# A change to a kernel

A Trainium2 kernel in raw Bass. Each change is traced through the code before it is run; then its result is given, and at the end why.

## The inputs

From the reference program:

~~~python
kernel_name = 'mk_dlrm_tower_d1_rec_r8_782db6'
~~~

The reference program's inputs, by name, type and shape:

~~~text
dense_ctx: float32 [2048, 16]
ids: int32 [2048, 32]
tbl_0: float32 [125000, 64]
tbl_1: float32 [1000, 64]
tbl_2: float32 [1000, 64]
tbl_3: float32 [1250, 64]
tbl_4: float32 [12500, 64]
tbl_5: float32 [1000, 64]
tbl_6: float32 [1250, 64]
tbl_7: float32 [12500, 64]
tbl_8: float32 [1250, 64]
tbl_9: float32 [1000, 64]
tbl_10: float32 [12500, 64]
tbl_11: float32 [1250, 64]
tbl_12: float32 [125000, 64]
tbl_13: float32 [125000, 64]
tbl_14: float32 [12500, 64]
tbl_15: float32 [12500, 64]
tbl_16: float32 [1000, 64]
tbl_17: float32 [12500, 64]
tbl_18: float32 [1000, 64]
tbl_19: float32 [1250, 64]
tbl_20: float32 [1000, 64]
tbl_21: float32 [12500, 64]
tbl_22: float32 [12500, 64]
tbl_23: float32 [1250, 64]
tbl_24: float32 [1000, 64]
tbl_25: float32 [1250, 64]
tbl_26: float32 [1000, 64]
tbl_27: float32 [1000, 64]
tbl_28: float32 [1000, 64]
tbl_29: float32 [1250, 64]
tbl_30: float32 [1000, 64]
tbl_31: float32 [1250, 64]
W_top1: float32 [544, 512]
b_top1: float32 [512]
W_top2: float32 [512, 256]
b_top2: float32 [256]
W_top3: float32 [256, 1]
L0_rec_kernels: float32 [496, 64, 64]
~~~

## The kernel

This version passes the check below.

~~~python
from contextlib import ExitStack
import concourse.bass as bass
from concourse import mybir
B, F, D = 2048, 32, 64
DENSE, H1, H2 = 16, 512, 256
P = 128
NQ = 4
QB = B // NQ
TILES = QB // P
STAGES = F // 2
GATHERS = 2 * TILES
GR = 4
IN_FLIGHT = 4
PR = 7
MR = 3
def pair_index(i, j):
    return i * F - i * (i + 1) // 2 + j - i - 1
DOUBLES = []
FIRST = []
for _a in range(STAGES):
    FIRST.append(len(DOUBLES))
    DOUBLES += [(_a, _a, _m, _m) for _m in range(_a)]
    if _a % 2:
        DOUBLES.append((_a - 1, _a, _a - 1, _a))
ND = len(DOUBLES)
GROUP = 4
NG = ND // GROUP
QUADS = ND // 2
GROUPS_OF_BLOCK = 8
NB = NG // GROUPS_OF_BLOCK
SUM_ROWS = F
ZLAST = SUM_ROWS + DENSE
def row_of(quad):
    return quad // (2 * GROUPS_OF_BLOCK), quad % (2 * GROUPS_OF_BLOCK)
K_LOADS = [4, 4, 8] + [16] * 7
K_OF = [n for n, size in enumerate(K_LOADS) for _ in range(size)]
BEFORE, AFTER = {}, {}
def group_of_stage(q, a):
    return min(NG * q - 4 + 2 * a, NG * q + FIRST[a] // GROUP - 1)
for _a in range(STAGES):
    _g = FIRST[_a] // GROUP - (_a > 8)
    BEFORE.setdefault((0, _g), []).append(("x", 0, _a))
for _q in range(1, NQ):
    for _n in range(H1 // P):
        AFTER.setdefault((_q, 1 + 2 * _n), []).append(("h1", _q - 1, _n))
    for _n in range(H2 // P):
        AFTER.setdefault((_q, 9 + 2 * _n), []).append(("h2", _q - 1, _n))
    AFTER.setdefault((_q, 13), []).append(("y", _q - 1, 0))
    for _a in range(STAGES):
        AFTER.setdefault(divmod(group_of_stage(_q, _a), NG), []).append(("x", _q, _a))
    AFTER.setdefault((_q, 28), []).append(("s", _q, 0))
AFTER.setdefault((0, 28), []).insert(0, ("s", 0, 0))
ORDER = [e for q in range(NQ) for g in range(NG) for e in BEFORE.get((q, g), []) + AFTER.get((q, g), [])]
PLACE = {e: n for n, e in enumerate(ORDER)}
def dlrm_tower(nc, ids, tables, kmat, dense_t, w1, b1, w2, b2, w3, out):
    fp32, i32 = mybir.dt.float32, mybir.dt.int32
    ALU = mybir.AluOpType
    ACT = mybir.ActivationFunctionType
    AX = mybir.AxisListType
    ctx = ExitStack()
    with ctx:
        def sb(name, shape, dt=fp32):
            return ctx.enter_context(nc.sbuf_tensor(name, shape, dt))
        def pb(name, shape, dt=fp32):
            return ctx.enter_context(nc.psum_tensor(name, shape, dt))
        def sem(name):
            return ctx.enter_context(nc.semaphore(name))
        k_sb = sb("k_sb", [P, ND, P])
        x_t = sb("x_t", [P, 2, STAGES, QB])
        gathered = sb("gathered", [P, GR, TILES, 2, D])
        prod = sb("prod", [P, PR, 2, QB])
        z_sb = sb("z_sb", [P, NB + 1, QB])
        z_nat = sb("z_nat", [P, 2, TILES, SUM_ROWS])
        w1_sb = sb("w1_sb", [P, NB + 1, H1])
        w2_sb = sb("w2_sb", [P, H1 // P, H2])
        h1_sb = sb("h1_sb", [P, H1 // P, QB])
        h2_sb = sb("h2_sb", [P, H2 // P, QB])
        y_sb = sb("y_sb", [1, QB])
        idx = sb("idx", [P, NQ * F * TILES], i32)
        ident = sb("ident", [P, P])
        sel = sb("sel", [P, 62])
        b1_sb = sb("b1_sb", [P, H1 // P])
        b2_sb = sb("b2_sb", [P, H2 // P])
        w3_sb = sb("w3_sb", [P, H2 // P])
        m_ps = pb("m_ps", [P, MR, 2, QB])
        acc = pb("acc", [P, QB])
        tr = pb("tr", [P, QB])
        zeroed = sem("zeroed")
        consts_ready = sem("consts_ready")
        sel_zeroed = sem("sel_zeroed")
        idx_loaded = sem("idx_loaded")
        k_loaded = [sem(f"k_loaded{n}") for n in range(len(K_LOADS))]
        small_loaded = sem("small_loaded")
        weights_loaded = sem("weights_loaded")
        dense_loaded = sem("dense_loaded")
        gather_landed = [sem(f"gather_landed{r}") for r in range(IN_FLIGHT)]
        tr_filled = sem("tr_filled")
        tr_kept = sem("tr_kept")
        unit_done = sem("unit_done")
        prod_ready = sem("prod_ready")
        reduced = sem("reduced")
        x_summed = sem("x_summed")
        z_kept = sem("z_kept")
        h1_summed = sem("h1_summed")
        h1_ready = sem("h1_ready")
        h2_summed = sem("h2_summed")
        h2_ready = sem("h2_ready")
        y_summed = sem("y_summed")
        y_ready = sem("y_ready")
        y_stored = sem("y_stored")
        LAST = NQ - 1
        def place(what, q, n):
            return PLACE[what, q, n] + 1
        block = ctx.enter_context(nc.Block())
        @block.gpsimd
        def _(pool):
            nc.gpsimd.memset(ident[:], 0.0).then_inc(zeroed, 1)
            pool.wait_ge(zeroed, 1)
            nc.gpsimd.affine_select(out=ident[:], in_=ident[:], compare_op=ALU.not_equal, fill=1.0,
                                    base=0, pattern=[[-1, P]], channel_multiplier=1).then_inc(consts_ready, 1)
            pool.wait_ge(idx_loaded, 16)
            for G in range(NQ * STAGES):
                q, a = divmod(G, STAGES)
                if G >= GR:
                    pool.wait_ge(tr_filled, place("x", *divmod(G - GR, STAGES)))
                    pool.wait_ge(x_summed, G - GR + 1)
                for n in range(GATHERS):
                    t, f = divmod(n, 2)
                    if q:
                        pool.wait_ge(prod_ready, GROUP * (group_of_stage(q, a) - 4) + n)
                    k = G * GATHERS + n
                    if k >= IN_FLIGHT:
                        pool.wait_ge(gather_landed[k % IN_FLIGHT], k // IN_FLIGHT * 16)
                    col = ((q * STAGES + a) * 2 + f) * TILES + t
                    nc.gpsimd.indirect_dma_start(
                        out=gathered[:, G % GR, t, f, :], out_offset=None, in_=tables[2 * (STAGES - 1 - a) + f],
                        in_offset=bass.IndirectOffsetOnAxis(ap=idx[:, col:col + 1], axis=0),
                    ).then_inc(gather_landed[k % IN_FLIGHT], 16)
        @block.sync
        def _(sp):
            sp.dma_start(idx[:], ids).then_inc(idx_loaded, 16)
            at = 0
            for n, size in enumerate(K_LOADS):
                sp.dma_start(k_sb[:, at:at + size, :], kmat[:, at * P:(at + size) * P].rearrange("p (d n) -> p d n", n=P)).then_inc(k_loaded[n], 16)
                at += size
            sp.dma_start(b1_sb[:], b1).then_inc(small_loaded, 16)
            sp.dma_start(b2_sb[:], b2).then_inc(small_loaded, 16)
            sp.dma_start(w3_sb[:], w3).then_inc(small_loaded, 16)
            sp.dma_start(w1_sb[:], w1.rearrange("(k p) n -> p k n", p=P)).then_inc(weights_loaded, 16)
            sp.dma_start(w2_sb[:], w2.rearrange("(k p) n -> p k n", p=P)).then_inc(weights_loaded, 16)
            for q in range(NQ):
                if q:
                    sp.wait_ge(tr_kept, place("h1", q - 1, H1 // P - 1))
                sp.dma_start(z_sb[SUM_ROWS:ZLAST, NB, :], dense_t[:, q * QB:(q + 1) * QB]).then_inc(dense_loaded, 16)
                if q:
                    sp.wait_ge(tr_kept, place("y", q - 1, 0))
                    sp.dma_start(out[:, (q - 1) * QB:q * QB], y_sb[:]).then_inc(y_stored, 16)
            sp.wait_ge(y_ready, 1)
            sp.dma_start(out[:, LAST * QB:NQ * QB], y_sb[:]).then_inc(y_stored, 16)
            sp.wait_ge(y_stored, 16 * NQ)
        @block.scalar
        def _(act):
            def keep_x(q, a):
                act.wait_ge(tr_filled, place("x", q, a))
                if q >= 2 and a == 0:
                    act.wait_ge(prod_ready, (q - 1) * ND)
                    act.wait_ge(reduced, (q - 1) * QUADS)
                nc.scalar.activation(x_t[:, q % 2, a, :], tr[:], ACT.Copy).then_inc(tr_kept, 1)
            def keep_h1(q, n):
                act.wait_ge(tr_filled, place("h1", q, n))
                nc.scalar.activation(h1_sb[:, n, :], tr[:], ACT.Relu, bias=b1_sb[:, n:n + 1]).then_inc(tr_kept, 1)
            def keep_h2(q, n):
                act.wait_ge(tr_filled, place("h2", q, n))
                nc.scalar.activation(h2_sb[:, n, :], tr[:], ACT.Relu, bias=b2_sb[:, n:n + 1]).then_inc(tr_kept, 1)
            def keep_y(q):
                act.wait_ge(tr_filled, place("y", q, 0))
                if q:
                    act.wait_ge(y_stored, 16 * q)
                nc.scalar.activation(y_sb[:], tr[0:1, :], ACT.Copy).then_inc(tr_kept, 1)
            def keep_sums(q):
                act.wait_ge(tr_filled, place("s", q, 0))
                nc.scalar.activation(z_sb[0:SUM_ROWS, NB, :], tr[0:SUM_ROWS, :], ACT.Copy).then_inc(tr_kept, 1)
            def keep(what, q, n):
                if what == "x":
                    keep_x(q, n)
                elif what == "s":
                    keep_sums(q)
                elif what == "h1":
                    keep_h1(q, n)
                elif what == "h2":
                    keep_h2(q, n)
                else:
                    keep_y(q)
            def keep_z(q, b):
                act.wait_ge(reduced, q * QUADS + 2 * GROUPS_OF_BLOCK * (b + 1))
                nc.scalar.activation(z_sb[:, b, :], acc[:], ACT.Copy).then_inc(z_kept, 1)
            act.wait_ge(small_loaded, 48)
            for q in range(NQ):
                for g in range(NG):
                    for what in BEFORE.get((q, g), ()):
                        keep(*what)
                    if g and g % GROUPS_OF_BLOCK == 0:
                        keep_z(q, g // GROUPS_OF_BLOCK - 1)
                    if g == 0 and q:
                        keep_z(q - 1, NB - 1)
                    for what in AFTER.get((q, g), ()):
                        keep(*what)
            keep_z(LAST, NB - 1)
            for n in range(H1 // P):
                act.wait_ge(h1_summed, n + 1)
                nc.scalar.activation(h1_sb[:, n, :], m_ps[:, n // 2, n % 2, :], ACT.Relu,
                                     bias=b1_sb[:, n:n + 1]).then_inc(h1_ready, 1)
            for n in range(H2 // P):
                act.wait_ge(h2_summed, n + 1)
                nc.scalar.activation(h2_sb[:, n, :], m_ps[:, 2, n, :], ACT.Relu,
                                     bias=b2_sb[:, n:n + 1]).then_inc(h2_ready, 1)
            act.wait_ge(y_summed, 1)
            act.wait_ge(y_stored, 16 * LAST)
            nc.scalar.activation(y_sb[:], tr[0:1, :], ACT.Copy).then_inc(y_ready, 1)
        @block.vector
        def _(dve):
            nc.vector.memset(sel[:], 0.0).then_inc(sel_zeroed, 1)
            dve.wait_ge(sel_zeroed, 1)
            nc.vector.memset(sel[0:D, 30:31], 1.0).then_inc(consts_ready, 1)
            nc.vector.memset(sel[D:P, 31:32], 1.0).then_inc(consts_ready, 1)
            def sum_x(q, a):
                G = q * STAGES + a
                for landed in gather_landed:
                    dve.wait_ge(landed, (G + 1) * GATHERS // IN_FLIGHT * 16)
                if q >= 2 and a == 0:
                    dve.wait_ge(tr_filled, place("s", q - 2, 0))
                nc.vector.tensor_reduce(z_nat[:, q % 2, :, 2 * a:2 * a + 2], gathered[:, G % GR, :, :, :],
                                        axis=AX.X, op=ALU.add).then_inc(x_summed, 1)
            def product(q, d):
                p, (_, _, u0, u1) = q * ND + d, DOUBLES[d]
                dve.wait_ge(unit_done, p + 1)
                if p >= PR:
                    dve.wait_ge(reduced, (p - PR) // 2 + 1)
                if u0 == u1:
                    other = x_t[:, q % 2, u0, :].unsqueeze(1).to_broadcast([P, 2, QB])
                else:
                    other = x_t[:, q % 2, u0:u1 + 1, :]
                nc.vector.tensor_tensor(prod[:, p % PR, :, :], m_ps[:, p % MR, :, :], other, ALU.mult).then_inc(prod_ready, 1)
            for q in range(NQ):
                for g in range(NG):
                    for what, h, n in BEFORE.get((q, g), ()):
                        if what == "x":
                            sum_x(h, n)
                    for d in range(GROUP * g, GROUP * (g + 1)):
                        product(q, d)
                    for what, h, n in AFTER.get((q, g), ()):
                        if what == "x":
                            sum_x(h, n)
        @block.tensor
        def _(pe):
            pe.wait_ge(consts_ready, 3)
            def free_tr(what, q, n):
                if PLACE[what, q, n]:
                    pe.wait_ge(tr_kept, PLACE[what, q, n])
            def transpose(q, a):
                G = q * STAGES + a
                for landed in gather_landed:
                    pe.wait_ge(landed, (G + 1) * GATHERS // IN_FLIGHT * 16)
                free_tr("x", q, a)
                for t in range(TILES):
                    last = nc.tensor.transpose(tr[:, t * P:(t + 1) * P],
                                               gathered[:, G % GR, t, :, :].rearrange("p f d -> p (f d)"), ident[:])
                last.then_inc(tr_filled, 1)
            def sums(q):
                pe.wait_ge(x_summed, (q + 1) * STAGES)
                for t in range(TILES):
                    last = nc.tensor.transpose(tr[0:SUM_ROWS, t * P:(t + 1) * P], z_nat[:, q % 2, t, :], ident[:])
                last.then_inc(tr_filled, 1)
            def layer1(n, to, done):
                nc.tensor.matmul(to, w1_sb[0:ZLAST, NB, n * P:(n + 1) * P], z_sb[0:ZLAST, NB, :], start=True, stop=False)
                for b in range(NB):
                    last = nc.tensor.matmul(to, w1_sb[:, b, n * P:(n + 1) * P], z_sb[:, b, :],
                                            start=False, stop=(b == NB - 1))
                last.then_inc(done, 1)
            def layer2(n, to, done):
                for c in range(H1 // P):
                    last = nc.tensor.matmul(to, w2_sb[:, c, n * P:(n + 1) * P], h1_sb[:, c, :],
                                            start=(c == 0), stop=(c == H1 // P - 1))
                last.then_inc(done, 1)
            def layer3(to, done):
                for c in range(H2 // P):
                    last = nc.tensor.matmul(to, w3_sb[:, c:c + 1], h2_sb[:, c, :],
                                            start=(c == 0), stop=(c == H2 // P - 1))
                last.then_inc(done, 1)
            def fill(what, q, n):
                if what == "x":
                    transpose(q, n)
                    return
                free_tr(what, q, n)
                if what == "s":
                    sums(q)
                elif what == "h1":
                    if n == 0:
                        pe.wait_ge(weights_loaded, 32)
                        pe.wait_ge(z_kept, (q + 1) * NB)
                        pe.wait_ge(dense_loaded, 16 * (q + 1))
                    layer1(n, tr[:], tr_filled)
                elif what == "h2":
                    pe.wait_ge(tr_kept, place("h1", q, H1 // P - 1))
                    layer2(n, tr[:], tr_filled)
                else:
                    pe.wait_ge(tr_kept, place("h2", q, H2 // P - 1))
                    layer3(tr[0:1, :], tr_filled)
            def multiply(q, d):
                p, (a0, a1, _, _) = q * ND + d, DOUBLES[d]
                if q == 0:
                    pe.wait_ge(k_loaded[K_OF[d]], 16)
                if d == 0 or a1 != DOUBLES[d - 1][1]:
                    pe.wait_ge(tr_kept, place("x", q, a1))
                if p >= MR:
                    pe.wait_ge(prod_ready, p - MR + 1)
                nc.tensor.matmul(m_ps[:, p % MR, 0, :], k_sb[0:D, d, :], x_t[0:D, q % 2, a0, :], start=True, stop=True)
                nc.tensor.matmul(m_ps[:, p % MR, 1, :], k_sb[D:P, d, :], x_t[D:P, q % 2, a1, :],
                                 start=True, stop=True).then_inc(unit_done, 1)
            def reduce(q, g):
                if g % GROUPS_OF_BLOCK == 0 and (q or g):
                    pe.wait_ge(z_kept, q * NB + g // GROUPS_OF_BLOCK)
                for n in (2 * g, 2 * g + 1):
                    _, row = row_of(n)
                    pe.wait_ge(prod_ready, q * ND + 2 * n + 2)
                    for c in range(4):
                        last = nc.tensor.matmul(acc[c * 32:c * 32 + 32, :], sel[:, 30 - 2 * row:62 - 2 * row],
                                                prod[:, (q * ND + 2 * n + c // 2) % PR, c % 2, :],
                                                start=(row == 0), stop=(row == 2 * GROUPS_OF_BLOCK - 1))
                    last.then_inc(reduced, 1)
            for q in range(NQ):
                for g in range(NG):
                    for what in BEFORE.get((q, g), ()):
                        fill(*what)
                    for d in range(GROUP * g, GROUP * (g + 1)):
                        multiply(q, d)
                    if g:
                        reduce(q, g - 1)
                    elif q:
                        reduce(q - 1, NG - 1)
                    for what in AFTER.get((q, g), ()):
                        fill(*what)
            reduce(LAST, NG - 1)
            pe.wait_ge(dense_loaded, 16 * NQ)
            pe.wait_ge(z_kept, NQ * NB)
            for n in range(H1 // P):
                layer1(n, m_ps[:, n // 2, n % 2, :], h1_summed)
            pe.wait_ge(h1_ready, H1 // P)
            for n in range(H2 // P):
                layer2(n, m_ps[:, 2, n, :], h2_summed)
            pe.wait_ge(h2_ready, H2 // P)
            pe.wait_ge(tr_kept, len(ORDER))
            layer3(tr[0:1, :], y_summed)
def kernel(**inputs):
    import numpy as np
    import concourse.bacc as bacc
    from concourse.bass_utils import run_bass_kernel_spmd
    ids = np.asarray(inputs["ids"])
    k_in = np.asarray(inputs["L0_rec_kernels"])
    w1_in = np.asarray(inputs["W_top1"])
    ids_l = ids.reshape(NQ, TILES, P, STAGES, 2)[:, :, :, ::-1, :].transpose(2, 0, 3, 4, 1)
    k_l = np.zeros((P, ND, P), k_in.dtype)
    w1_l = np.zeros((NB + 1, P, H1), w1_in.dtype)
    for d, (a0, a1, u0, u1) in enumerate(DOUBLES):
        b, row = row_of(d // 2)
        for half, (a, u) in enumerate(((a0, u0), (a1, u1))):
            i = 2 * (STAGES - 1 - a) + half
            for t in range(2):
                j = 2 * (STAGES - 1 - u) + t
                if i == j or (u0 != u1 and t == half):
                    continue
                p = pair_index(min(i, j), max(i, j))
                k_l[half * D:half * D + D, d, t * D:t * D + D] = k_in[p] if i < j else k_in[p].T
                w1_l[b, 32 * ((d % 2) * 2 + half) + 2 * row + t] = w1_in[F + p]
    for f in range(F):
        w1_l[NB, F - 2 - 2 * (f // 2) + f % 2] = w1_in[f]
    w1_l[NB, SUM_ROWS:ZLAST] = w1_in[w1_in.shape[0] - DENSE:]
    arrays = {
        "ids": np.ascontiguousarray(ids_l).reshape(P, NQ * F * TILES),
        "kmat": k_l.reshape(P, ND * P),
        "dense_t": np.ascontiguousarray(np.asarray(inputs["dense_ctx"]).T),
        "w1": w1_l.reshape((NB + 1) * P, H1),
        "b1": np.ascontiguousarray(np.asarray(inputs["b_top1"]).reshape(H1 // P, P).T),
        "w2": np.ascontiguousarray(inputs["W_top2"]),
        "b2": np.ascontiguousarray(np.asarray(inputs["b_top2"]).reshape(H2 // P, P).T),
        "w3": np.ascontiguousarray(np.asarray(inputs["W_top3"]).reshape(H2 // P, P).T),
    }
    for f in range(F):
        arrays[f"tbl_{f}"] = np.ascontiguousarray(inputs[f"tbl_{f}"])
    nc = bacc.Bacc("TRN2", target_bir_lowering=False, num_devices=1)
    aps = {name: nc.dram_tensor(f"in_{name}", a.shape, mybir.dt.from_np(a.dtype), kind="ExternalInput").ap()
           for name, a in arrays.items()}
    out = nc.dram_tensor("out_y", (1, B), mybir.dt.float32, kind="ExternalOutput").ap()
    dlrm_tower(nc, aps["ids"], [aps[f"tbl_{f}"] for f in range(F)], aps["kmat"], aps["dense_t"],
               aps["w1"], aps["b1"], aps["w2"], aps["b2"], aps["w3"], out)
    r = run_bass_kernel_spmd(nc, [{f"in_{n}": a for n, a in arrays.items()}], core_ids=[0])
    return np.asarray(r.results[0]["out_y"]).reshape(B, 1)
~~~

## The check

Each version is built for the chip and then run in the instruction-level simulator with its race detector on. The run must end, and the outputs must be finite and agree with the reference within bounds. A version can fail by a data race, a semaphore race, a deadlock, NaN or inf, wrong values, a read of memory that it has not written, or a refusal by the build. The simulator fills memory that was never written with NaN and refuses most reads of bytes that still belong to an earlier tile. The race detector takes semaphore waits and drains, with what follows from them, as order. Queue order serves between TensorE's matmuls and transposes, except in the row-tile case below; on another engine it does not order a compute instruction's write after an earlier compute instruction's read, whatever the distance. It also counts as data races, when nothing orders them, two engines on one PSUM bank and 32-partition quadrant, reads included; two matmuls from different row tiles of one tiling mode into one bank and quadrant; and two Pool instructions in which different Q7 cores both read or both write the same 16 partitions, the cores being counted from each operand's start partition. A wait on an engine's compute instruction covers its earlier compute instructions. Most reads of SBUF or PSUM bytes last written under another tensor's name are refused, padding included.

## Change 1, to the kernel above

~~~diff
--- before.py
+++ after.py
@@ -2,7 +2,7 @@
 import concourse.bass as bass
 from concourse import mybir
 B, F, D = 2048, 32, 64
-DENSE, H1, H2 = 16, 512, 256
+DENDE, H1, H2 = 16, 512, 256
 P = 128
 NQ = 4
 QB = B // NQ
@@ -10,8 +10,9 @@
 STAGES = F // 2
 GATHERS = 2 * TILES
 GR = 4
+XR = 20
 IN_FLIGHT = 4
-PR = 7
+PR = 12
 MR = 3
 def pair_index(i, j):
     return i * F - i * (i + 1) // 2 + j - i - 1
@@ -23,35 +24,43 @@
     if _a % 2:
         DOUBLES.append((_a - 1, _a, _a - 1, _a))
 ND = len(DOUBLES)
-GROUP = 4
+GROUP = 8
 NG = ND // GROUP
 QUADS = ND // 2
-GROUPS_OF_BLOCK = 8
+LAST_USE = [0] * STAGES
+for _d, _e in enumerate(DOUBLES):
+    for _a in _e:
+        LAST_USE[_a] = _d
+GROUPS_OF_BLOCK = 4
 NB = NG // GROUPS_OF_BLOCK
+ZSHORT = NB
+NZ = NB + 1
 SUM_ROWS = F
-ZLAST = SUM_ROWS + DENSE
+ZLAST = SUM_ROWS + DENDE
 def row_of(quad):
-    return quad // (2 * GROUPS_OF_BLOCK), quad % (2 * GROUPS_OF_BLOCK)
+    return quad // 16, quad % 16
 K_LOADS = [4, 4, 8] + [16] * 7
 K_OF = [n for n, size in enumerate(K_LOADS) for _ in range(size)]
-BEFORE, AFTER = {}, {}
-def group_of_stage(q, a):
-    return min(NG * q - 4 + 2 * a, NG * q + FIRST[a] // GROUP - 1)
+def step_of_stage(q, a):
+    return ND * (q - 1) + 88 + 8 * a
+AHEAD = {}
 for _a in range(STAGES):
-    _g = FIRST[_a] // GROUP - (_a > 8)
-    BEFORE.setdefault((0, _g), []).append(("x", 0, _a))
+    _s = FIRST[_a] - 3
+    AHEAD.setdefault((0, max(0, min(_s, 86 - 2 * (STAGES - 1 - _a))) if _a > 1 else 0), []).append(("x", 0, _a))
+AHEAD.setdefault((0, ND - 2), []).append(("s", 0, 0))
 for _q in range(1, NQ):
     for _n in range(H1 // P):
-        AFTER.setdefault((_q, 1 + 2 * _n), []).append(("h1", _q - 1, _n))
+        AHEAD.setdefault((_q, 14 + 8 * _n), []).append(("h1", _q - 1, _n))
     for _n in range(H2 // P):
-        AFTER.setdefault((_q, 9 + 2 * _n), []).append(("h2", _q - 1, _n))
-    AFTER.setdefault((_q, 13), []).append(("y", _q - 1, 0))
+        AHEAD.setdefault((_q, 46 + 8 * _n), []).append(("h2", _q - 1, _n))
+    AHEAD.setdefault((_q, 62), []).append(("y", _q - 1, 0))
     for _a in range(STAGES):
-        AFTER.setdefault(divmod(group_of_stage(_q, _a), NG), []).append(("x", _q, _a))
-    AFTER.setdefault((_q, 28), []).append(("s", _q, 0))
-AFTER.setdefault((0, 28), []).insert(0, ("s", 0, 0))
-ORDER = [e for q in range(NQ) for g in range(NG) for e in BEFORE.get((q, g), []) + AFTER.get((q, g), [])]
+        AHEAD.setdefault(divmod(step_of_stage(_q, _a), ND), []).append(("x", _q, _a))
+    AHEAD.setdefault((_q, 84), []).append(("s", _q, 0))
+ORDER = [e for q in range(NQ) for s in range(ND) for e in AHEAD.get((q, s), [])]
 PLACE = {e: n for n, e in enumerate(ORDER)}
+KEEP_Z = {GROUP * (GROUPS_OF_BLOCK * b + 1) - 1: b - 1 for b in range(1, NB)}
+KEEP_LAST_Z = GROUP - 1
 def dlrm_tower(nc, ids, tables, kmat, dense_t, w1, b1, w2, b2, w3, out):
     fp32, i32 = mybir.dt.float32, mybir.dt.int32
     ALU = mybir.AluOpType
@@ -66,12 +75,12 @@
         def sem(name):
             return ctx.enter_context(nc.semaphore(name))
         k_sb = sb("k_sb", [P, ND, P])
-        x_t = sb("x_t", [P, 2, STAGES, QB])
-        gathered = sb("gathered", [P, GR, TILES, 2, D])
+        x_t = sb("x_t", [P, XR, QB])
+        gathered = sb("gathered", [P, TILES, GR, 2 * D])
         prod = sb("prod", [P, PR, 2, QB])
-        z_sb = sb("z_sb", [P, NB + 1, QB])
+        z_sb = sb("z_sb", [P, NZ, QB])
         z_nat = sb("z_nat", [P, 2, TILES, SUM_ROWS])
-        w1_sb = sb("w1_sb", [P, NB + 1, H1])
+        w1_sb = sb("w1_sb", [P, NZ, H1])
         w2_sb = sb("w2_sb", [P, H1 // P, H2])
         h1_sb = sb("h1_sb", [P, H1 // P, QB])
         h2_sb = sb("h2_sb", [P, H2 // P, QB])
@@ -127,13 +136,13 @@
                 for n in range(GATHERS):
                     t, f = divmod(n, 2)
                     if q:
-                        pool.wait_ge(prod_ready, GROUP * (group_of_stage(q, a) - 4) + n)
+                        pool.wait_ge(prod_ready, step_of_stage(q, a) - 24 + n)
                     k = G * GATHERS + n
                     if k >= IN_FLIGHT:
                         pool.wait_ge(gather_landed[k % IN_FLIGHT], k // IN_FLIGHT * 16)
                     col = ((q * STAGES + a) * 2 + f) * TILES + t
                     nc.gpsimd.indirect_dma_start(
-                        out=gathered[:, G % GR, t, f, :], out_offset=None, in_=tables[2 * (STAGES - 1 - a) + f],
+                        out=gathered[:, t, G % GR, f * D:(f + 1) * D], out_offset=None, in_=tables[2 * (STAGES - 1 - a) + f],
                         in_offset=bass.IndirectOffsetOnAxis(ap=idx[:, col:col + 1], axis=0),
                     ).then_inc(gather_landed[k % IN_FLIGHT], 16)
         @block.sync
@@ -151,7 +160,7 @@
             for q in range(NQ):
                 if q:
                     sp.wait_ge(tr_kept, place("h1", q - 1, H1 // P - 1))
-                sp.dma_start(z_sb[SUM_ROWS:ZLAST, NB, :], dense_t[:, q * QB:(q + 1) * QB]).then_inc(dense_loaded, 16)
+                sp.dma_start(z_sb[SUM_ROWS:ZLAST, ZSHORT, :], dense_t[:, q * QB:(q + 1) * QB]).then_inc(dense_loaded, 16)
                 if q:
                     sp.wait_ge(tr_kept, place("y", q - 1, 0))
                     sp.dma_start(out[:, (q - 1) * QB:q * QB], y_sb[:]).then_inc(y_stored, 16)
@@ -162,10 +171,11 @@
         def _(act):
             def keep_x(q, a):
                 act.wait_ge(tr_filled, place("x", q, a))
-                if q >= 2 and a == 0:
-                    act.wait_ge(prod_ready, (q - 1) * ND)
-                    act.wait_ge(reduced, (q - 1) * QUADS)
-                nc.scalar.activation(x_t[:, q % 2, a, :], tr[:], ACT.Copy).then_inc(tr_kept, 1)
+                G = q * STAGES + a
+                if G >= XR:
+                    old_q, old_a = divmod(G - XR, STAGES)
+                    act.wait_ge(prod_ready, old_q * ND + LAST_USE[old_a] + 1)
+                nc.scalar.activation(x_t[:, G % XR, :], tr[:], ACT.Copy).then_inc(tr_kept, 1)
             def keep_h1(q, n):
                 act.wait_ge(tr_filled, place("h1", q, n))
                 nc.scalar.activation(h1_sb[:, n, :], tr[:], ACT.Relu, bias=b1_sb[:, n:n + 1]).then_inc(tr_kept, 1)
@@ -179,7 +189,7 @@
                 nc.scalar.activation(y_sb[:], tr[0:1, :], ACT.Copy).then_inc(tr_kept, 1)
             def keep_sums(q):
                 act.wait_ge(tr_filled, place("s", q, 0))
-                nc.scalar.activation(z_sb[0:SUM_ROWS, NB, :], tr[0:SUM_ROWS, :], ACT.Copy).then_inc(tr_kept, 1)
+                nc.scalar.activation(z_sb[0:SUM_ROWS, ZSHORT, :], tr[0:SUM_ROWS, :], ACT.Copy).then_inc(tr_kept, 1)
             def keep(what, q, n):
                 if what == "x":
                     keep_x(q, n)
@@ -192,19 +202,17 @@
                 else:
                     keep_y(q)
             def keep_z(q, b):
-                act.wait_ge(reduced, q * QUADS + 2 * GROUPS_OF_BLOCK * (b + 1))
+                act.wait_ge(reduced, q * QUADS + GROUP // 2 * GROUPS_OF_BLOCK * (b + 1))
                 nc.scalar.activation(z_sb[:, b, :], acc[:], ACT.Copy).then_inc(z_kept, 1)
             act.wait_ge(small_loaded, 48)
             for q in range(NQ):
-                for g in range(NG):
-                    for what in BEFORE.get((q, g), ()):
+                for s in range(ND):
+                    for what in AHEAD.get((q, s), ()):
                         keep(*what)
-                    if g and g % GROUPS_OF_BLOCK == 0:
-                        keep_z(q, g // GROUPS_OF_BLOCK - 1)
-                    if g == 0 and q:
+                    if s in KEEP_Z:
+                        keep_z(q, KEEP_Z[s])
+                    if q and s == KEEP_LAST_Z:
                         keep_z(q - 1, NB - 1)
-                    for what in AFTER.get((q, g), ()):
-                        keep(*what)
             keep_z(LAST, NB - 1)
             for n in range(H1 // P):
                 act.wait_ge(h1_summed, n + 1)
@@ -229,28 +237,26 @@
                     dve.wait_ge(landed, (G + 1) * GATHERS // IN_FLIGHT * 16)
                 if q >= 2 and a == 0:
                     dve.wait_ge(tr_filled, place("s", q - 2, 0))
-                nc.vector.tensor_reduce(z_nat[:, q % 2, :, 2 * a:2 * a + 2], gathered[:, G % GR, :, :, :],
+                nc.vector.tensor_reduce(z_nat[:, q % 2, :, 2 * a:2 * a + 2],
+                                        gathered[:, :, G % GR, :].rearrange("p t (f d) -> p t f d", d=D),
                                         axis=AX.X, op=ALU.add).then_inc(x_summed, 1)
             def product(q, d):
                 p, (_, _, u0, u1) = q * ND + d, DOUBLES[d]
                 dve.wait_ge(unit_done, p + 1)
                 if p >= PR:
                     dve.wait_ge(reduced, (p - PR) // 2 + 1)
+                at = (q * STAGES + u0) % XR
                 if u0 == u1:
-                    other = x_t[:, q % 2, u0, :].unsqueeze(1).to_broadcast([P, 2, QB])
+                    other = x_t[:, at, :].unsqueeze(1).to_broadcast([P, 2, QB])
                 else:
-                    other = x_t[:, q % 2, u0:u1 + 1, :]
+                    other = x_t[:, at:at + 2, :]
                 nc.vector.tensor_tensor(prod[:, p % PR, :, :], m_ps[:, p % MR, :, :], other, ALU.mult).then_inc(prod_ready, 1)
             for q in range(NQ):
-                for g in range(NG):
-                    for what, h, n in BEFORE.get((q, g), ()):
+                for d in range(ND):
+                    for what, h, a in AHEAD.get((q, d), ()):
                         if what == "x":
-                            sum_x(h, n)
-                    for d in range(GROUP * g, GROUP * (g + 1)):
-                        product(q, d)
-                    for what, h, n in AFTER.get((q, g), ()):
-                        if what == "x":
-                            sum_x(h, n)
+                            sum_x(h, a)
+                    product(q, d)
         @block.tensor
         def _(pe):
             pe.wait_ge(consts_ready, 3)
@@ -264,16 +270,20 @@
                 free_tr("x", q, a)
                 for t in range(TILES):
                     last = nc.tensor.transpose(tr[:, t * P:(t + 1) * P],
-                                               gathered[:, G % GR, t, :, :].rearrange("p f d -> p (f d)"), ident[:])
+                                               gathered[:, t, G % GR, :], ident[:])
                 last.then_inc(tr_filled, 1)
             def sums(q):
                 pe.wait_ge(x_summed, (q + 1) * STAGES)
                 for t in range(TILES):
                     last = nc.tensor.transpose(tr[0:SUM_ROWS, t * P:(t + 1) * P], z_nat[:, q % 2, t, :], ident[:])
                 last.then_inc(tr_filled, 1)
-            def layer1(n, to, done):
-                nc.tensor.matmul(to, w1_sb[0:ZLAST, NB, n * P:(n + 1) * P], z_sb[0:ZLAST, NB, :], start=True, stop=False)
-                for b in range(NB):
+            def layer1_begin(n, to):
+                nc.tensor.matmul(to, w1_sb[0:ZLAST, ZSHORT, n * P:(n + 1) * P], z_sb[0:ZLAST, ZSHORT, :],
+                                 start=True, stop=False)
+                for b in range(NB - 2):
+                    nc.tensor.matmul(to, w1_sb[:, b, n * P:(n + 1) * P], z_sb[:, b, :], start=False, stop=False)
+            def layer1_end(n, to, done):
+                for b in (NB - 2, NB - 1):
                     last = nc.tensor.matmul(to, w1_sb[:, b, n * P:(n + 1) * P], z_sb[:, b, :],
                                             start=False, stop=(b == NB - 1))
                 last.then_inc(done, 1)
@@ -299,7 +309,8 @@
                         pe.wait_ge(weights_loaded, 32)
                         pe.wait_ge(z_kept, (q + 1) * NB)
                         pe.wait_ge(dense_loaded, 16 * (q + 1))
-                    layer1(n, tr[:], tr_filled)
+                    layer1_begin(n, tr[:])
+                    layer1_end(n, tr[:], tr_filled)
                 elif what == "h2":
                     pe.wait_ge(tr_kept, place("h1", q, H1 // P - 1))
                     layer2(n, tr[:], tr_filled)
@@ -314,37 +325,41 @@
                     pe.wait_ge(tr_kept, place("x", q, a1))
                 if p >= MR:
                     pe.wait_ge(prod_ready, p - MR + 1)
-                nc.tensor.matmul(m_ps[:, p % MR, 0, :], k_sb[0:D, d, :], x_t[0:D, q % 2, a0, :], start=True, stop=True)
-                nc.tensor.matmul(m_ps[:, p % MR, 1, :], k_sb[D:P, d, :], x_t[D:P, q % 2, a1, :],
+                nc.tensor.matmul(m_ps[:, p % MR, 0, :], k_sb[0:D, d, :], x_t[0:D, (q * STAGES + a0) % XR, :],
+                                 start=True, stop=True)
+                nc.tensor.matmul(m_ps[:, p % MR, 1, :], k_sb[D:P, d, :], x_t[D:P, (q * STAGES + a1) % XR, :],
                                  start=True, stop=True).then_inc(unit_done, 1)
             def reduce(q, g):
                 if g % GROUPS_OF_BLOCK == 0 and (q or g):
                     pe.wait_ge(z_kept, q * NB + g // GROUPS_OF_BLOCK)
-                for n in (2 * g, 2 * g + 1):
+                for n in range(GROUP // 2 * g, GROUP // 2 * (g + 1)):
                     _, row = row_of(n)
                     pe.wait_ge(prod_ready, q * ND + 2 * n + 2)
                     for c in range(4):
                         last = nc.tensor.matmul(acc[c * 32:c * 32 + 32, :], sel[:, 30 - 2 * row:62 - 2 * row],
                                                 prod[:, (q * ND + 2 * n + c // 2) % PR, c % 2, :],
-                                                start=(row == 0), stop=(row == 2 * GROUPS_OF_BLOCK - 1))
+                                                start=(row == 0), stop=(row == 15))
                     last.then_inc(reduced, 1)
             for q in range(NQ):
-                for g in range(NG):
-                    for what in BEFORE.get((q, g), ()):
+                for d in range(ND):
+                    for what in AHEAD.get((q, d), ()):
                         fill(*what)
-                    for d in range(GROUP * g, GROUP * (g + 1)):
-                        multiply(q, d)
-                    if g:
-                        reduce(q, g - 1)
-                    elif q:
-                        reduce(q - 1, NG - 1)
-                    for what in AFTER.get((q, g), ()):
-                        fill(*what)
+                    multiply(q, d)
+                    if d % GROUP == GROUP - 1:
+                        if d >= GROUP:
+                            reduce(q, d // GROUP - 1)
+                        elif q:
+                            reduce(q - 1, NG - 1)
             reduce(LAST, NG - 1)
             pe.wait_ge(dense_loaded, 16 * NQ)
+            pe.wait_ge(tr_kept, place("s", LAST, 0))
+            pe.wait_ge(z_kept, NQ * NB - 1)
+            pe.wait_ge(prod_ready, NQ * ND)
+            for n in range(H1 // P):
+                layer1_begin(n, m_ps[:, n // 2, n % 2, :])
             pe.wait_ge(z_kept, NQ * NB)
             for n in range(H1 // P):
-                layer1(n, m_ps[:, n // 2, n % 2, :], h1_summed)
+                layer1_end(n, m_ps[:, n // 2, n % 2, :], h1_summed)
             pe.wait_ge(h1_ready, H1 // P)
             for n in range(H2 // P):
                 layer2(n, m_ps[:, 2, n, :], h2_summed)
@@ -360,7 +375,10 @@
     w1_in = np.asarray(inputs["W_top1"])
     ids_l = ids.reshape(NQ, TILES, P, STAGES, 2)[:, :, :, ::-1, :].transpose(2, 0, 3, 4, 1)
     k_l = np.zeros((P, ND, P), k_in.dtype)
-    w1_l = np.zeros((NB + 1, P, H1), w1_in.dtype)
+    w1_l = np.zeros((NZ, P, H1), w1_in.dtype)
+    def pair(i, j):
+        p = pair_index(min(i, j), max(i, j))
+        return (k_in[p] if i < j else k_in[p].T), w1_in[F + p]
     for d, (a0, a1, u0, u1) in enumerate(DOUBLES):
         b, row = row_of(d // 2)
         for half, (a, u) in enumerate(((a0, u0), (a1, u1))):
@@ -369,17 +387,15 @@
                 j = 2 * (STAGES - 1 - u) + t
                 if i == j or (u0 != u1 and t == half):
                     continue
-                p = pair_index(min(i, j), max(i, j))
-                k_l[half * D:half * D + D, d, t * D:t * D + D] = k_in[p] if i < j else k_in[p].T
-                w1_l[b, 32 * ((d % 2) * 2 + half) + 2 * row + t] = w1_in[F + p]
+                k_l[half * D:half * D + D, d, t * D:t * D + D], w1_l[b, 32 * ((d % 2) * 2 + half) + 2 * row + t] = pair(i, j)
     for f in range(F):
-        w1_l[NB, F - 2 - 2 * (f // 2) + f % 2] = w1_in[f]
-    w1_l[NB, SUM_ROWS:ZLAST] = w1_in[w1_in.shape[0] - DENSE:]
+        w1_l[ZSHORT, F - 2 - 2 * (f // 2) + f % 2] = w1_in[f]
+    w1_l[ZSHORT, SUM_ROWS:ZLAST] = w1_in[w1_in.shape[0] - DENDE:]
     arrays = {
         "ids": np.ascontiguousarray(ids_l).reshape(P, NQ * F * TILES),
         "kmat": k_l.reshape(P, ND * P),
         "dense_t": np.ascontiguousarray(np.asarray(inputs["dense_ctx"]).T),
-        "w1": w1_l.reshape((NB + 1) * P, H1),
+        "w1": w1_l.reshape(NZ * P, H1),
         "b1": np.ascontiguousarray(np.asarray(inputs["b_top1"]).reshape(H1 // P, P).T),
         "w2": np.ascontiguousarray(inputs["W_top2"]),
         "b2": np.ascontiguousarray(np.asarray(inputs["b_top2"]).reshape(H2 // P, P).T),
~~~

### Trace

1. Hunks in order.
 - Constants: `DENSE` becomes `DENDE`; `XR = 20` is new; `PR` 7 to 12; `GROUP` 4 to 8; `GROUPS_OF_BLOCK` 8 to 4; `LAST_USE`, `ZSHORT`, `NZ` are new; `row_of` has literal 16s.
 - Schedule: `BEFORE`/`AFTER` by group become `AHEAD` by step; `KEEP_Z` and `KEEP_LAST_Z` are new.
 - Buffers: `x_t` becomes a 20-slot ring; `gathered` is reordered to [t, slot, 2D].
 - Pool: the gather's `prod_ready` threshold and its output slice.
 - SP: the dense slice uses `ZSHORT`.
 - ACT: `keep_x` waits by `LAST_USE`; `keep_z` counts; the loop runs by step.
 - DVE: the `tensor_reduce` view, the `x_t` slot, the loop by step.
 - PE: transpose source, `layer1` split in two, ring indices in `multiply`, 4 quads per `reduce`, loop by step, tail waits.
 - Host: `pair` helper, `NZ` shapes.

2. Constants by hand. `DOUBLES` holds 120 + 8 = 128 entries, so ND = 128, QUADS = 64. NG = 128/8 = 16 and NB = 16/4 = 4, as before (32/8). `row_of` gave 2*8 = 16 earlier, so the literal agrees. `DENDE` is used in its definition, `ZLAST` and the host slice; no use of `DENSE` remains in the printed code, so the rename is consistent.

3. SBUF space, bytes per partition: k_sb 65536, x_t 20*2048 = 40960, gathered 8192, prod 12*4096 = 49152, z_sb 10240, z_nat 1024, w1 10240, w2 4096, h1 8192, h2 4096, y 2048, idx 2048, ident 512, sel 248, small 32. The sum is 206616. The Trainium skill's SBUF page gives about 208 KiB usable, 212992. The version before needed 4096 more. It fits.

4. Stage placement. FIRST = 0, 0, 2, 4, 8, 12, 18, 24, 32, 40, 50, 60, 72, 84, 98, 112. In q = 0, x0, x1, x2 sit at step 0, x3 at 1, x4 at 5, x5 at 9, x6 at 15, each no later than its FIRST. For q ≥ 1, `step_of_stage` puts a = 0 at 88 of the quarter before, a = 5 at step 0, a = 15 at step 80; FIRST[5] = 12, FIRST[15] = 112. Each operand is placed before its first use.

5. Does the ring of 20 lose a live stage? G = 20 is (1, 4), placed at (0, 120), and overwrites (0, 0). LAST_USE[0] = 112, so `act.wait_ge(prod_ready, old_q * ND + LAST_USE[old_a] + 1)` waits 113. Product 112 itself waited `unit_done` 113, so ACT's wait covers the PE reads as well as the DVE reads. Middle case (2, 0), G = 32, evicts (0, 12) and waits 125, at step 216. The pair read `x_t[:, at:at + 2, :]` has `at` even and at most 18, so it stays inside 20 slots. Closed by that wait.

6. The `gathered` layout: writer `gathered[:, t, G % GR, f * D:(f + 1) * D]`, readers `gathered[:, t, G % GR, :]` and the reduce view split (f d). The bytes match, and a slot is reused only after `tr_filled` and `x_summed` for G-4.

7. The `prod` ring against the coarser groups. Three lines bind PE and DVE:
 `if p >= MR: pe.wait_ge(prod_ready, p - MR + 1)`
 `if p >= PR: dve.wait_ge(reduced, (p - PR) // 2 + 1)`
 `if d % GROUP == GROUP - 1: if d >= GROUP: reduce(q, d // GROUP - 1)`
 The reduce is issued after `multiply(q, d)` in the step. Does the 12-slot ring cover the distance between a product and the reduce that frees its slot?
 - q = 0, d = 7: `d >= GROUP` is false and q is 0, so no reduce is issued.
 - d = 8 to 14: no reduce. `multiply(0, 14)` waits prod_ready 12, that is products 0 to 11, none of which has p ≥ 12. It passes.
 - d = 15: `multiply(0, 15)` waits prod_ready 15 - 3 + 1 = 13, so product 12 must have finished.
 - Product 12 on DVE: p ≥ 12, so it waits reduced ≥ (12 - 12)//2 + 1 = 1.
 - The first increment of `reduced` is in `reduce(0, 0)`, on the PE queue after `multiply(0, 15)`.
 PE waits for DVE, DVE waits for PE, and `reduced` stays 0. No other line increments `reduced`, and `prod_ready` is raised only by `product`.

8. Could a work item placed ahead break the cycle? At d = 15 PE first fills x6: its gather G = 6 needs x_summed 3 and `tr_filled` of x2, both met early, so PE reaches the wait. If PE stuck there instead, `reduce(0, 0)` would still lie behind it. DVE at product 12 has `unit_done` 13 already, so only `reduced` holds it. ACT's first `keep_z` is at step 39, and it raises `z_kept` only. Nothing outside the cycle can free it.

9. Check the same formula on the version before, so that the count is resolved. With PR = 7 and GROUP = 4, at d = 4k+3 PE waits for product 4k, which needs reduced (4k-7)//2 + 1 = 2k-3, while `reduce` through group k-2 has given 2k-2. It clears by one quad. Now, at d = 8k+7 PE waits for product 8k+4, which needs 4k-3, while reduces through group k-2 have given 4k-4. It is short by one quad, starting at k = 1. The arithmetic explains the pass before and the stall now.

10. Remaining places. `keep_z` thresholds: 4*4*(b+1) = 16(b+1) quads, met by `reduce(4b+3)` issued at step 32b+39; `KEEP_Z` has 39, 71, 103, and `KEEP_LAST_Z` 7 follows `reduce(q-1, 15)` at step 7. Consistent.
 The tail's `layer1_begin` opens four groups in m_ps banks 0 to 3, one bank each, after `prod_ready` NQ*ND, so DVE has left those banks. The PSUM page's warning on two open groups concerns one bank; here the banks differ. Blocks 0 and 1 of `z_sb` are covered by z_kept 15.
 Host `pair` assigns the same two values as before.

11. Races before the stall: `m_ps` slots are still guarded by the `prod_ready` wait, and `tr` by `free_tr` and `tr_filled`. In the first 15 steps no `acc` access happens and no ring slot is rewritten unguarded. Build legality: operands keep their engines and memories, and partition ranges are unchanged.

12. Weighing: one fault, certain on every schedule, in the first quarter at step 15. The PE waits for product 12, and product 12 waits for a reduce that is queued behind that very wait. No earlier race, refusal or unwritten read was found. The forecast is a hang, with PE at `prod_ready` ≥ 13 and DVE at `reduced` ≥ 1.

Verdict before the run: it deadlocks (chance of passing: 2 in 100).

### Result

The version deadlocked.

~~~text
DeadlockException: Deadlock detected!
simulate(): machine quiescent with 53 timeline(s) still parked — deadlock:
  core 0 I-2626: parked on SemWait { wait: SyncWait { sync_type: semaphore, id: 122, ant_name: Some("tr_kept"), wait_mode: sem_ge_imm, wait_value: Some(31), wait_reg: None }, receive_overhead_ns: 0 }
  core 0 I-2658: parked on SemWait { wait: SyncWait { sync_type: semaphore, id: 121, ant_name: Some("tr_filled"), wait_mode: sem_ge_imm, wait_value: Some(8), wait_reg: None }, receive_overhead_ns: 8 }
  core 0 I-2976: parked on SemWait { wait: SyncWait { sync_type: semaphore, id: 125, ant_name: Some("reduced"), wait_mode: sem_ge_imm, wait_value: Some(1), wait_reg: None }, receive_overhead_ns: 7 }
[cut]
~~~

## Trying a fix

Step 7 found this fault: `reduced` ≥ 1 is product 12's wait on DVE; `tr_filled` ≥ 8 is `keep_x(0, 7)` on ACT, due at step 21; `tr_kept` ≥ 31 is SP's wait for h1. `PR = 12` leaves step 9's bound one short; 13 meets it.

~~~diff
--- before.py
+++ after.py
@@ -13,5 +13,5 @@
 XR = 20
 IN_FLIGHT = 4
-PR = 12
+PR = 13
 MR = 3
 def pair_index(i, j):
~~~

At d = 8k+7 the PE waits for product 8k+4, which now needs (8k-9)//2 + 1 = 4k-4 quads, exactly what the earlier reduces gave; other steps need no more. Product 12 takes a fresh slot. `prod` grows by 4096 to a total of 210712 bytes per partition, the same as the version that passed. The remaining risk is a fault behind step 15; the `z_kept`, ring and gather waits, recounted, all find their producers ahead. Chance of passing: 91 in 100.

The patched version passed the check.

The run confirms that with `PR = 13` the stall is gone and nothing behind step 15 fails; the patched version was not run on a chip. It cures the fault by supplying the missing slot. It adds no wait and gives up no part of the change, only the 4096 bytes per partition that the change had saved. The bound is met with no quad to spare; by the same count, issuing `reduce` before `multiply(q, d)` in that step would also have met it, though that was not run.

## Why change 1 failed

The rule comes from the code: each engine issues its waits in queue order, and `reduced` is raised only in `reduce`, on the PE queue. The ring has to hold every product not yet reduced that the PE waits for before it issues the next reduce. Before the change, shorter groups kept that reduce near enough for 7 slots.

A chip would hang too: the Trainium skill's hang guide names unsatisfiable semaphore waits as a usual cause.

The trace in hindsight. The forecast was right, and step 7 decided it. The pass with one more slot bears out step 9, whose recount found the changed version exactly one quad short. Step 8's claim that x6 is still filled is settled by the `tr_filled` 8 wait. Step 3's sum of 206616 bytes is right too.

The failing run never reached the tail of step 10. The patched version did, and passed, so that reading holds, as do the ring of step 5 and the layout of step 6. The "PE at `prod_ready` ≥ 13" of step 12 follows from the code but is not among the printed waits.

To carry over. When a change alters a ring's depth, or how many steps pass before the consumer that frees its slots, compute, at each of the consumer's waits on the producer before each release, how many releases the producer needs to pass and how many stand ahead of that wait on the consumer's queue.
